# A change to a kernel

A Trainium2 kernel in raw Bass. Each change is traced through the code before it is run; then its result is given, and at the end why.

## The inputs

From the reference program:

~~~python
kernel_name = 'mk_decoder_preln_d1_seqx_r8_05e152'
~~~

The reference program's inputs, by name, type and shape:

~~~text
x: float32 [32, 128, 128]
ctx_1024: float32 [32, 128, 128]
L0_attn_w_qkv: float32 [384, 128]
L0_attn_w_out: float32 [128, 128]
L0_xattn_Wq: float32 [128, 128]
L0_xattn_bq: float32 [128]
L0_xattn_Wk: float32 [128, 128]
L0_xattn_bk: float32 [128]
L0_xattn_Wv: float32 [128, 128]
L0_xattn_bv: float32 [128]
L0_xattn_Wo: float32 [128, 128]
L0_xattn_bo: float32 [128]
L0_ffn_gate_w: float32 [128, 8]
L0_ffn_w1: float32 [8, 128, 512]
L0_ffn_w2: float32 [8, 512, 128]
~~~

## The kernel

This version passes the check below. Parts that the changes do not touch are left out, as marked.

~~~python
import math
import numpy as np
import concourse.bass as bass
from concourse import mybir
P = 128
B = 32
HEADS, HD = 16, 8
BLK = 32
NBLK = P // BLK
G = 4
NG = HEADS // G
WIN = 2 * BLK
PAIRS = HEADS // 2
VC = 2 * HD + 2
SELF_WINDOW, CROSS_WINDOW = 32, 16
SCALE = 1.0 / math.sqrt(HD)
EPS = 1e-5
MASKED = -1e30
E, F, TOPK = 8, 512, 2
FC = F // P
TOKENS = B * P
CAP = TOKENS + P
ROW = P + 4
SLOTS = (TOKENS * TOPK + E * (P - 1)) // P
U = 8
BLOCKS = -(-SLOTS // U) * U
C_IDENT = 0
C_COS = C_IDENT + P
C_SIN = C_COS + 2 * P
C_MASKS = C_SIN + 2 * P
C_HEAD = C_MASKS + 2 * WIN
C_GROUP = C_HEAD + G
C_BEFORE = C_GROUP + NG
C_IOTA = C_BEFORE + P
C_ROWNO = C_IOTA + E
C_REGION = C_ROWNO + 1
C_BLOCKNO = C_REGION + E
C_END = C_BLOCKNO + BLOCKS
KEYS_OF = [(0, None), (0, 1), (2, 1), (2, 3)]
BLOCK_ORDER = (0, 2, 1, 3)
# ... lines 41 to 53 left out
        for slot in range(2):
# ... lines 55 to 73 left out
def build(nc, x_in, ctxT_in, consts_in, wself_in, wcross_in, cols_in, rows_in, gate_in, w1_in, w2_in, out, parts=3):
    from contextlib import ExitStack
    F32, BF16, I32, U32 = mybir.dt.float32, mybir.dt.bfloat16, mybir.dt.int32, mybir.dt.uint32
    ALU, ACT, AX = mybir.AluOpType, mybir.ActivationFunctionType, mybir.AxisListType
    ctx = ExitStack()
    with ctx:
        def sb(name, shape, dt=F32):
            return ctx.enter_context(nc.sbuf_tensor(name, shape, dt))
        def pb(name):
            return ctx.enter_context(nc.psum_tensor(name, [P, 512], F32))
        def sem(name):
            return ctx.enter_context(nc.semaphore(name))
        sent = nc.dram_tensor("sent_rows", [(E + 1) * CAP, ROW], F32, kind="Internal").ap()
        results = nc.dram_tensor("expert_results", [TOPK * TOKENS, P], F32, kind="Internal").ap()
        x = sb("x", [P, B * P])
        consts = sb("consts", [P, C_END])
        wself = sb("wself", [P, 6 * P])
        wcross = sb("wcross", [P, 4 * P])
        cols = sb("cols", [P, 2])
        rows = sb("rows", [P, 2 * P])
        gate = sb("gate", [P, E])
        w1 = sb("w1", [P, E * F])
        w2 = sb("w2", [P, E * F])
        ident_bf = sb("ident_bf", [P, P], BF16)
        minus_ident_bf = sb("minus_ident_bf", [P, P], BF16)
        masks_bf = sb("masks_bf", [P, 2 * WIN], BF16)
        ones_bf = sb("ones_bf", [P, P], BF16)
        before_bf = sb("before_bf", [P, P], BF16)
# ... lines 102 to 110 left out
        turned_cos = sb("turned_cos", [P, 2, P])
        turned_sin = sb("turned_sin", [P, 2, P])
        qk = sb("qk", [P, 2, P])
        q_groups = sb("q_groups", [P, NG, P])
        k_heads = sb("k_heads", [P, G, P + BLK])
        shift = sb("shift", [P, HEADS], BF16)
        probs = sb("probs", [P, HEADS * WIN])
        probsT = sb("probsT", [P, PAIRS, P])
        values = sb("values", [P, 4, NBLK, PAIRS, VC])
        inv_sum = sb("inv_sum", [P, PAIRS, 2])
        att = sb("att", [P, P])
        attT = sb("attT", [P, P])
        p_scores = [pb("p_scores0"), pb("p_scores1")]
        p_probsT = [pb("p_probsT0"), pb("p_probsT1")]
        p_qk, p_v, p_att, p_misc = pb("p_qk"), pb("p_v"), pb("p_att"), pb("p_misc")
# ... lines 126 to 140 left out
        slot_u = sb("slot_u", [P, 4, TOPK], U32)
        result_no = sb("result_no", [P, 2, TOPK])
        pad_row = sb("pad_row", [P, ROW])
        pad_f = sb("pad_f", [P, E + 1])
        pad_u = sb("pad_u", [P, E + 1], U32)
        count_i = sb("count_i", [P, E], I32)
        nblocks_i = sb("nblocks_i", [P, E], I32)
        nblocks = sb("nblocks", [P, E])
# ... lines 149 to 161 left out
        result_at = sb("result_at", [P, U], U32)
        p_gotT, p_hidden, p_y = [p_misc[:, 0:P], p_qk[:, 0:P]], p_scores, [p_att[:, 0:P], p_v[:, 0:P]]
        CH = 4
        back = sb("back", [P, 2, TOPK, CH, P])
        s_x = [sem(f"x_loaded{i}") for i in range(2)]
        s_w = sem("weights_loaded")
        s_moe_w = sem("expert_weights_loaded")
        s_const = sem("constants_made")
        s_zero = sem("buffers_cleared")
# ... lines 171 to 174 left out
        s_qkraw, s_rot, s_qk = sem("qk_in_psum"), sem("rotary_parts"), sem("qk_made")
        s_spread = sem("qk_spread")
        s_scores, s_max, s_shifted = sem("scores_made"), sem("max_made"), sem("scores_shifted")
        s_probs, s_pTraw, s_pT = sem("probs_made"), sem("probsT_in_psum"), sem("probsT_made")
# ... lines 179 to 186 left out
        s_pads, s_padsent, s_table, s_tab = sem("pads_made"), sem("pads_sent"), sem("table_steps"), sem("table_made")
        s_got = [sem(f"rows_got{i}") for i in range(U)]
        s_back = [sem(f"results_sent{i}") for i in range(U)]
        s_gTraw, s_gT, s_up, s_gelu = sem("gotT_in_psum"), sem("gotT_made"), sem("hidden_in_psum"), sem("hidden_made")
        s_w1_now, s_w2_now, s_down, s_y = sem("w1_copied"), sem("w2_copied"), sem("y_in_psum"), sem("y_weighted")
        s_read = [sem(f"results_read{i}") for i in range(2)]
        s_plain = sem("waits_standing_alone")
        s_sum, s_out = sem("results_added"), sem("out_written")
        block = ctx.enter_context(nc.Block())
        def cv(at, n):
            return consts[:, at:at + n]
        def x_of(n):
            return x[:, bass.ts(n, P)]
        ident = cv(C_IDENT, P)
        def key_step(j):
            first, second = KEYS_OF[j]
            at = BLOCK_ORDER.index(first)
            return at, (NBLK if second is None else BLOCK_ORDER.index(second)) - at
        def pair_of_blocks(tile, j):
            at, step = key_step(j)
            n = tile.ndim if hasattr(tile, "ndim") else 2
            if n == 2:
                v = tile.rearrange("p (b k) -> p b k", k=BLK)
                return v[:, at:at + step + 1:step, :]
            v = tile.rearrange("p h (b k) -> p h b k", k=BLK)
            return v[:, :, at:at + step + 1:step, :]
        FIRST = -5
        TURN = 4
        SPAN = [(2, B), (8, B + 5)]
        def steps(eng, kind, step):
            loop_from, last = SPAN[kind]
            turns = (B - 5 - loop_from) // TURN
            for c in range(FIRST, loop_from):
                step(0, c)
            with eng.Fori(0, turns) as h:
                for c in range(loop_from, loop_from + TURN):
                    step(h, c)
            for c in range(loop_from + TURN * turns, last + 1):
                step(0, c)
        def runs(h, c, lead):
            return not isinstance(h, int) or 0 <= c + lead < B
        def wait(eng, s, value):
            if not isinstance(value, int) or value > 0:
                eng.wait_ge(s, value)
        def plain(eng):
            eng.sem_inc(s_plain, 1)
        @block.sync
        def _(sp):
            xv = x_in.rearrange("b s d -> s b d")
            xs = x[:, :].rearrange("p (b d) -> p b d", d=P)
            sp.dma_start(consts[:, :], consts_in).then_inc(s_w, 16)
            sp.dma_start(xs[:, 0:4, :], xv[:, 0:4, :]).then_inc(s_x[0], 16)
            sp.dma_start(wself[:, :], wself_in).then_inc(s_w, 16)
            sp.dma_start(wcross[:, :], wcross_in).then_inc(s_w, 16)
            sp.dma_start(cols[:, :], cols_in).then_inc(s_w, 16)
            sp.dma_start(rows[:, :], rows_in.partition_broadcast(P)).then_inc(s_w, 16)
            sp.dma_start(gate[:, :], gate_in).then_inc(s_w, 16)
            for b in (4, 11, 18, 25):
                sp.dma_start(xs[:, b:b + 7, :], xv[:, b:b + 7, :]).then_inc(s_x[1], 16)
            sp.dma_start(w1[:, :], w1_in).then_inc(s_moe_w, 16)
            sp.dma_start(w2[:, :], w2_in).then_inc(s_moe_w, 16)
            for slot in range(2):
                sp.dma_start(ctxT[:, slot, :], ctxT_in[slot]).then_inc(s_ctx[slot], 16)
            if parts > 1:
              with sp.Fori(1, B // 2) as h:
                for slot in range(2):
                    sp.wait_ge(s_vraw, 2 * h + (B + slot - 1))
                    sp.dma_start(ctxT[:, slot, :], ctxT_in[bass.ds(2 * h + slot, 1)].rearrange("o p t -> (o p) t")).then_inc(s_ctx[slot], 16)
            if parts > 2:
                for slot in range(U):
                    sp.wait_ge(s_back[slot], 16 * BLOCKS // U)
                rv = results.rearrange("(n s) d -> s n d", s=P)
                ov = out.rearrange("b s d -> s b d")
                def read(t):
                    if t >= 2:
                        sp.wait_ge(s_sum, TOPK * (t - 1))
                    for k in range(TOPK):
                        sp.dma_start(back[:, t % 2, k, :, :], rv[:, k * B + t * CH:k * B + (t + 1) * CH, :]).then_inc(s_read[t % 2], 16)
                read(0)
                for t in range(B // CH):
                    if t + 1 < B // CH:
                        read(t + 1)
                    sp.wait_ge(s_sum, TOPK * (t + 1))
                    sp.dma_start(ov[:, t * CH:(t + 1) * CH, :], xs[:, t * CH:(t + 1) * CH, :]).then_inc(s_out, 16)
                sp.wait_ge(s_out, 16 * (B // CH))
            if parts < 3:
                sp.wait_ge(s_res, B * parts)
                sp.dma_start(out.rearrange("b s d -> s b d"), x[:, :].rearrange("p (b d) -> p b d", d=P)).then_inc(s_w, 16)
                sp.wait_ge(s_w, 16 * 7)
        def attention(kind):
            base = B * kind
            own = kind == 0
# ... lines 279 to 282 left out
            def pe_step(h, c):
                def at(lead):
                    return TURN * h + (c + lead)
                def count(lead):
                    return TURN * h + (c + lead + base)
                if runs(h, c, 1):
                    n = count(1)
                    for half in range(2):
                        wait(nc.tensor, s_probs, 2 * n - 1 + half)
                        nc.tensor.matmul(p_scores[half][:, :], ident_bf[:, :],
                                         masks_bf[:, kind * WIN:(kind + 1) * WIN].unsqueeze(1).to_broadcast([P, HEADS // 2, WIN]),
                                         start=True, stop=False, skip_group_check=True)
# ... lines 295 to 344 left out
                if runs(h, c, 2):
                    n = count(2)
                    wait(nc.tensor, s_v, n)
                    src = xnT[:, (c + 2) % 2, :] if own else ctxT[:, (c + 2) % 2, :]
                    for t, j in enumerate((1, 2, 3)):
                        at0, step = key_step(j)
                        for quarter in range(4):
                            pos = at0 + step * (quarter % 2)
                            mm = nc.tensor.matmul(p_v[quarter * BLK:(quarter + 1) * BLK, t * P:(t + 1) * P],
                                                  src[:, pos * BLK:(pos + 1) * BLK], wv, start=True, stop=True)
                    mm.then_inc(s_vraw, 1)
                if runs(h, c, 1):
                    n = count(1)
                    for half in range(2):
                        nc.tensor.wait_ge(s_max, 2 * n + 1 + half)
                        mm = nc.tensor.matmul(p_scores[half][:, :], minus_ident_bf[:, :],
                                              shift[:, half * 8:half * 8 + 8].unsqueeze(2).to_broadcast([P, 8, WIN]),
# ... lines 362 to 391 left out
            def act_step(h, c):
                def count(lead):
                    return TURN * h + (c + lead + base)
# ... lines 395 to 412 left out
                if runs(h, c, 1):
                    n = count(1)
                    for half in range(2):
                        nc.scalar.wait_ge(s_shifted, 2 * n + 1 + half)
                        wait(nc.scalar, s_pTraw, 2 * n - 1 + half)
                        nc.scalar.activation(probs[:, half * 512:half * 512 + 512], p_scores[half][:, :], ACT.Exp, scale=SCALE).then_inc(s_probs, 1)
                if runs(h, c, 3):
                    n = count(3)
                    nc.scalar.wait_ge(s_xTraw, n + 1)
# ... lines 422 to 429 left out
                def count(lead):
                    return TURN * h + (c + lead + base)
# ... lines 432 to 456 left out
            def dve_step(h, c):
                def at(lead):
                    return TURN * h + (c + lead)
                def count(lead):
                    return TURN * h + (c + lead + base)
                norm_now, norm3_now = runs(h, c, 4), not own and runs(h, c, -2)
                if runs(h, c, 1):
                    n = count(1)
                    for half in range(2):
                        nc.vector.wait_ge(s_scores, 2 * n + 1 + half)
                        wait(nc.vector, s_shifted, 2 * n - 1 + half)
                        nc.vector.tensor_reduce(shift[:, half * 8:half * 8 + 8],
                                                    p_scores[half][:, :].rearrange("p (h k) -> p h k", k=WIN), AX.X, ALU.max).then_inc(s_max, 1)
                if runs(h, c, -1):
                    n = count(-1)
                    nc.vector.wait_ge(s_proj, n + 1)
                    if not own:
                        nc.vector.wait_ge(s_bo, n - base + 1)
                    nc.vector.tensor_tensor(x_of(at(-1)), x_of(at(-1)), p_proj, ALU.add).then_inc(s_res, 1)
                if own and runs(h, c, 2):
                    n = count(2)
                    nc.vector.wait_ge(s_qkraw, n + 1)
                    wait(nc.vector, s_spread, n)
                    if True:
                        pq = p_qk[:, :].rearrange("p (t f k) -> p t f k", t=2, f=2)
                        nc.vector.tensor_tensor(turned_cos[:, :, :], pq[:, 0], cv(C_COS, 2 * P).rearrange("p (f k) -> p f k", f=2), ALU.mult)
                        nc.vector.tensor_tensor(turned_sin[:, :, :], pq[:, 1], cv(C_SIN, 2 * P).rearrange("p (f k) -> p f k", f=2), ALU.mult).then_inc(s_rot, 1)
                        nc.vector.wait_ge(s_rot, n + 1)
                        nc.vector.tensor_tensor(qk[:, :, :], turned_cos[:, :, :], turned_sin[:, :, :], ALU.add).then_inc(s_qk, 1)
                if norm_now or norm3_now:
                    n = count(4)
                    nc.vector.wait_ge(s_rstd, n + 1)
# ... lines 489 to 499 left out
                if runs(h, c, 2):
# ... lines 501 to 504 left out
                    if n_is_first(n):
                        nc.vector.wait_ge(s_zero, 3)
                    for t in range(2):
                        lo = t * WIN
                        for j0, j1, n_rows in ((1, NBLK, WIN), (0, 1, BLK)):
                            src_j = 0 if j0 == 0 else j0 - 1
                            src = p_v[lo:lo + n_rows, src_j * P:(src_j + j1 - j0) * P].rearrange(
                                "p (j m t d) -> p j m t d", m=PAIRS, t=2, d=HD)[:, :, :, t, :]
                            dst = values[lo:lo + n_rows, slot, j0:j1, :, t * HD:(t + 1) * HD]
                            if own:
                                a = nc.vector.tensor_copy(dst, src)
                            else:
                                bv = rows[lo:lo + n_rows, 0:P].rearrange("p (m t d) -> p m t d", t=2, d=HD)[:, :, t, :]
                                a = nc.vector.tensor_tensor(dst, src, bv.unsqueeze(1).to_broadcast([n_rows, j1 - j0, PAIRS, HD]), ALU.add)
                    a.then_inc(s_v, 1)
                if runs(h, c, 0):
                    n = count(0)
# ... lines 522 to 529 left out
                if runs(h, c, 5) or (not own and runs(h, c, -1)):
                    n = count(5)
                    wait(nc.vector, s_rstd, n)
                    if runs(h, c, 5):
                        plain(nc.vector)
                        nc.vector.bn_stats(stats[:, 0, :], x_of(at(5))).then_inc(s_stats, 1)
                    if not own and runs(h, c, -1):
                        nc.vector.wait_ge(s_res, count(-1) + 1)
# ... lines 538 to 548 left out
                if not own:
                    route_dve(h, c)
            return pe_step, act_step, pool_step, dve_step
        def n_is_first(n):
            return isinstance(n, int) and n == 0
        CHOOSE_STEPS, PLACE_STEPS = 6, 8
        def choosing(h, c):
            if c % 2 == 0 and runs(h, c, -4):
                return True, TURN // 2 * h + (c - 4) // 2
            return False, None
        def placing(h, c):
            if c % 2 == 1 and runs(h, c, -5):
                return True, TURN // 2 * h + (c - 5) // 2
            return False, None
# ... lines 563 to 582 left out
        def route_bank(eng, h, c):
            now, pair = choosing(h, c)
            if now:
                eng.wait_ge(s_choose, CHOOSE_STEPS * pair + 1)
            now, pair = placing(h, c)
            if now:
                eng.wait_ge(s_begun, pair + 1)
        def route_act(h, c):
            if runs(h, c, -2):
                n = TURN * h + (c - 2)
                nc.scalar.wait_ge(s_x3Traw, n + 1)
                wait(nc.scalar, s_gate, n)
                nc.scalar.copy(x3T[:, :], p_x3T).then_inc(s_x3T, 1)
        def fill_rows(h, c):
            if runs(h, c, -4):
                n = TURN * h + (c - 4)
                t = c % 4
                if not isinstance(h, int) or c - 4 >= 4:
                    nc.scalar.wait_ge(s_sent[t], 32 * h + 32 * ((c - 4) // 4))
                nc.scalar.wait_ge(s_xn3, n + 1)
                nc.scalar.copy(row[:, t, :, 0:P], xn3[:, t:t + 1, :].to_broadcast([P, TOPK, P])).then_inc(s_rows, 1)
        def ratio_act(h, c):
            now, pair = choosing(h, c)
            if now:
                nc.scalar.wait_ge(s_choose, CHOOSE_STEPS * pair + 3)
                wait(nc.scalar, s_place, PLACE_STEPS * pair - PLACE_STEPS + 4)
                for t in range(2):
                    a = nc.scalar.activation(ratio[:, t, :], top[:, t, 0:1], ACT.Exp, bias=top[:, t, 1:2], scale=-1.0)
                a.then_inc(s_ratio, 1)
        def route_pool(h, c):
            if runs(h, c, -6):
                t = (c - 6) % 4
                nc.gpsimd.wait_ge(s_slot, TURN // 2 * h + (c - 6) // 2 + 1)
                nc.gpsimd.wait_ge(s_rows, TURN * h + (c - 6) + 1)
                plain(nc.gpsimd)
                for k in range(TOPK):
                    nc.gpsimd.indirect_dma_start(out=sent, out_offset=bass.IndirectOffsetOnAxis(ap=slot_u[:, t, k:k + 1], axis=0),
                                                 in_=row[:, t, k, :], in_offset=None).then_inc(s_sent[t], 16)
        def route_dve_bank(h, c):
            V = nc.vector
# ... lines 623 to 634 left out
        def route_dve(h, c):
            V = nc.vector
            now, pair = choosing(h, c)
            if now:
                def done(op):
                    op.then_inc(s_choose, 1)
                def needs(j):
                    V.wait_ge(s_choose, CHOOSE_STEPS * pair + j)
                needs(1)
                wait(V, s_ratio, pair)
                plain(V)
                done(V.max(top[:, 0, :], logits[:, 0, :]))
                done(V.max(top[:, 1, :], logits[:, 1, :]))
                needs(3)
                plain(V)
                done(V.max_index(top_at[:, 0, :], top[:, 0, :], logits[:, 0, :]))
                done(V.max_index(top_at[:, 1, :], top[:, 1, :], logits[:, 1, :]))
                needs(5)
                done(V.tensor_copy(top_atf[:, :, :], top_at[:, :, 0:TOPK]))
                needs(6)
                wait(V, s_placed, pair)
                V.tensor_tensor(onehot[:, 0:2 * TOPK, :], cv(C_IOTA, E).unsqueeze(1).to_broadcast([P, 2 * TOPK, E]),
                                top_atf[:, :, :].rearrange("p t k -> p (t k)").unsqueeze(2).to_broadcast([P, 2 * TOPK, E]),
                                ALU.is_equal).then_inc(s_onehot, 1)
            now, pair = placing(h, c)
            if now:
                def done(op):
                    op.then_inc(s_place, 1)
                def needs(j):
                    V.wait_ge(s_place, PLACE_STEPS * pair + j)
                V.wait_ge(s_ratio, pair + 1)
                done(V.tensor_scalar(ratio1[:, :, :], ratio[:, :, :], 1.0, None, ALU.add))
                half = slice((c - 5) % 4, (c - 5) % 4 + 2)
                if not isinstance(h, int) or c - 5 >= 4:
                    for t in range(half.start, half.stop):
                        V.wait_ge(s_sent[t], 32 * h + 32 * ((c - 5) // 4))
                needs(2)
                done(V.reciprocal(row[:, half, 0, P:P + 1], ratio1[:, :, :]))
                needs(3)
                done(V.tensor_tensor(row[:, half, 1, P:P + 1], row[:, half, 0, P:P + 1], ratio[:, :, :], ALU.mult))
                needs(1)
                V.wait_ge(s_onehot, pair + 1)
                done(V.tensor_tensor(mine[:, :, :], place[:, :, :], onehot[:, 0:2 * TOPK, :], ALU.mult))
                done(V.tensor_copy(row[:, half, :, P + 1:P + 2].squeeze(3), result_no[:, :, :]))
                needs(5)
                done(V.tensor_reduce(slot_f[:, :], mine[:, :, :], AX.X, ALU.add))
                needs(6)
                done(V.tensor_scalar(result_no[:, :, :], result_no[:, :, :], float(2 * P), None, ALU.add))
                needs(8)
                V.tensor_copy(slot_u[:, half, :].rearrange("p t k -> p (t k)"), slot_f[:, :]).then_inc(s_slot, 1)
        def route_table():
            V = nc.vector
            count = [0]
            def chain(op):
                op.then_inc(s_table, 1)
                count[0] += 1
                V.wait_ge(s_table, count[0])
            taken = begin[:, :]
            V.wait_ge(s_begun, B // 2)
            chain(V.tensor_scalar(pad_f[:, 0:E], taken, consts[:, C_ROWNO:C_ROWNO + 1], None, ALU.add))
            chain(V.tensor_scalar(pad_f[:, E:E + 1], consts[:, C_ROWNO:C_ROWNO + 1], float(E * CAP), None, ALU.add))
            V.tensor_copy(pad_u[:, :], pad_f[:, :]).then_inc(s_pads, 1)
            chain(V.tensor_tensor(nblocks[:, :], taken, cv(C_REGION, E), ALU.subtract))
            chain(V.tensor_scalar(count_i[:, :], nblocks[:, :], float(P - 1), None, ALU.add))
            chain(V.tensor_scalar(nblocks_i[:, :], count_i[:, :], 7, None, ALU.arith_shift_right))
            chain(V.tensor_copy(ends[:, 0, :], nblocks_i[:, :]))
            for s_, step in enumerate((1, 2, 4)):
                V.tensor_copy(ends[:, s_ + 1, 0:step], ends[:, s_, 0:step])
                chain(V.tensor_tensor(ends[:, s_ + 1, step:E], ends[:, s_, step:E], ends[:, s_, 0:E - step], ALU.add))
            chain(V.tensor_scalar(skip[:, :], ends[:, 0, :], -float(P), float(CAP), ALU.mult, ALU.add))
            number = cv(C_BLOCKNO, BLOCKS)
            chain(V.tensor_tensor(past[:, :, :], number.unsqueeze(2).to_broadcast([P, BLOCKS, E]),
                                  ends[:, 3:4, :].to_broadcast([P, BLOCKS, E]), ALU.is_ge))
            chain(V.tensor_reduce(block_f[:, 0, :], past[:, :, :], AX.X, ALU.add))
            chain(V.tensor_scalar(block_f[:, 0, :], block_f[:, 0, :], float(E - 1), float(F), ALU.min, ALU.mult))
            chain(V.tensor_tensor(past[:, :, :], past[:, :, :], skip[:, :].unsqueeze(1).to_broadcast([P, BLOCKS, E]), ALU.mult))
            chain(V.tensor_reduce(block_f[:, 1, :], past[:, :, :], AX.X, ALU.add))
            chain(V.scalar_tensor_tensor(out=block_f[:, 1, :], in0=number, scalar=float(P), in1=block_f[:, 1, :], op0=ALU.mult, op1=ALU.add))
            chain(V.tensor_scalar(block_f[:, 1, :], block_f[:, 1, :], float(E * CAP), None, ALU.min))
            V.tensor_copy(block_tab[:, :, :], block_f[:, :, :]).then_inc(s_tab, 1)
        LEAD = 6
        def expert_steps(eng, step):
            loop_from = U + 1
            turns = (BLOCKS - LEAD - loop_from) // U
            cols = {}
            for c in range(-2, loop_from):
                step(0, c, cols)
            with eng.Fori(0, turns) as h:
                cols = {}
                for c in range(loop_from, loop_from + U):
                    step(h, c, cols)
            cols = {}
            for c in range(loop_from + U * turns, BLOCKS + 1):
                step(0, c, cols)
        def block_there(h, c, lead):
            return not isinstance(h, int) or 0 <= c + lead < BLOCKS
        def table_at(which, i):
            return block_tab[0:1, which, bass.ds(i, 1)]
# ... lines 733 to 756 left out
        def read_rows(h, c, lead, n):
            slot = (c + lead) % U
            if not isinstance(h, int) or c + lead >= U:
                nc.scalar.wait_ge(s_y, n + lead + 1 - U)
            first = nc.scalar.value_load(table_at(1, n + lead), min_val=0, max_val=E * CAP)
            nc.scalar.dma_start(got[:, slot, :], sent[bass.ds(first, P), :]).then_inc(s_got[slot], 16)
# ... lines 763 to 779 left out
            def col(lead):
                if c + lead not in cols:
                    cols[c + lead] = nc.vector.value_load(table_at(0, n + lead), min_val=0, max_val=(E - 1) * F)
                return cols[c + lead]
# ... lines 784 to 808 left out
        kinds = [attention(0), attention(1)]
        @block.tensor
        def _(pe):
            pe.wait_ge(s_w, 16 * 6)
            pe.wait_ge(s_const, 6)
            pe.wait_ge(s_zero, 4)
            for k in range(min(parts, 2)):
                steps(pe, k, kinds[k][0])
            if parts > 2:
                pe.wait_ge(s_slot, B // 2)
                expert_steps(pe, expert_pe)
        @block.scalar
        def _(act):
            for k in range(min(parts, 2)):
                steps(act, k, kinds[k][1])
            if parts > 2:
                act.wait_ge(s_tab, 1)
                for slot in range(4):
                    act.wait_ge(s_sent[slot], 16 * TOPK * B // 4)
                act.wait_ge(s_padsent, 16 * (E + 1))
                expert_steps(act, expert_act)
        @block.gpsimd
        def _(pool):
            nc.gpsimd.memset(k_heads[:, :, :], 0.0).then_inc(s_zero, 1)
            pool.wait_ge(s_w, 16 * 6)
            pool.wait_ge(s_const, 8)
            pool.wait_ge(s_zero, 4)
            for k in range(min(parts, 2)):
                steps(pool, k, kinds[k][2])
            if parts > 2:
                pool.wait_ge(s_pads, 2)
                for e in range(E + 1):
                    nc.gpsimd.indirect_dma_start(out=sent, out_offset=bass.IndirectOffsetOnAxis(ap=pad_u[:, e:e + 1], axis=0),
                                                 in_=pad_row[:, :], in_offset=None).then_inc(s_padsent, 16)
                expert_steps(pool, expert_pool)
        @block.vector
        def _(dve):
            dve.wait_ge(s_w, 16 * 6)
            nc.vector.tensor_copy(ident_bf[:, :], ident).then_inc(s_const, 1)
            nc.vector.tensor_scalar(minus_ident_bf[:, :], ident, -1.0, None, ALU.mult).then_inc(s_const, 1)
            nc.vector.tensor_copy(masks_bf[:, :], cv(C_MASKS, 2 * WIN)).then_inc(s_const, 1)
            nc.vector.memset(eps[:, :], EPS).then_inc(s_const, 1)
            nc.vector.memset(minus_half[:, :], -0.5).then_inc(s_const, 1)
            nc.vector.memset(ones_bf[:, :], 1.0).then_inc(s_const, 1)
            nc.vector.tensor_copy(before_bf[:, :], cv(C_BEFORE, P)).then_inc(s_const, 1)
            nc.vector.memset(onehot[:, 2 * TOPK:, :], 0.0).then_inc(s_const, 1)
            nc.vector.memset(values[:, :, :, :, :], 0.0).then_inc(s_zero, 1)
            dve.wait_ge(s_zero, 2)
            every = values[:, :, :, :, :].rearrange("p s j m v -> p (s j m) v")
            nc.vector.memset(every[0:WIN, :, 2 * HD:2 * HD + 1], 1.0).then_inc(s_zero, 1)
            nc.vector.memset(every[WIN:P, :, 2 * HD + 1:VC], 1.0).then_inc(s_zero, 1)
            nc.vector.memset(mean_var[:, :, :], 1.0)
            nc.vector.memset(row[:, :, :, P + 2:ROW], 0.0)
            nc.vector.memset(pad_row[:, :], 0.0).then_inc(s_pads, 1)
            nc.vector.tensor_copy(begin[:, :], cv(C_REGION, E)).then_inc(s_const, 1)
            rowno = consts[:, C_ROWNO:C_ROWNO + 1]
            for t in range(2):
                for k in range(TOPK):
                    nc.vector.tensor_scalar(result_no[:, t, k:k + 1], rowno, float(k * TOKENS + t * P), None, ALU.add).then_inc(s_const, 1)
            dve.wait_ge(s_pads, 1)
            nc.vector.tensor_scalar(pad_row[:, P + 1:P + 2], rowno, float(TOPK * TOKENS), None, ALU.add).then_inc(s_const, 1)
            dve.wait_ge(s_const, 14)
            dve.wait_ge(s_x[0], 16)
            dve.wait_ge(s_x[1], 64)
            for k in range(min(parts, 2)):
                steps(dve, k, kinds[k][3])
            if parts > 2:
                route_table()
                dve.wait_ge(s_moe_w, 32)
                dve.wait_ge(s_tab, 1)
                expert_steps(dve, expert_dve)
                for t in range(B // CH):
                    dve.wait_ge(s_read[t % 2], 32 * (t // 2 + 1))
                    for k in range(TOPK):
                        part = x[:, t * CH * P:(t + 1) * CH * P].rearrange("p (b d) -> p b d", d=P)
                        if k:
                            dve.wait_ge(s_sum, TOPK * t + k)
                        nc.vector.tensor_tensor(part, part, back[:, t % 2, k, :, :], ALU.add).then_inc(s_sum, 1)
def laid_out(i):
    f = lambda a: np.asarray(a)
    qkv, wo = f(i["L0_attn_w_qkv"]), f(i["L0_attn_w_out"])
    half = np.arange(P).reshape(HEADS, 2, HD // 2)[:, ::-1].reshape(-1)
    q, k, v = qkv[0:P], qkv[P:2 * P], qkv[2 * P:]
    order = np.concatenate([np.arange(b * BLK, (b + 1) * BLK) for b in BLOCK_ORDER])
    c = np.ascontiguousarray
    return {
        "x_in": c(f(i["x"])),
        "ctxT_in": c(f(i["ctx_1024"])[:, order].transpose(0, 2, 1)),
        "consts_in": shape_constants(),
        "wself_in": c(np.concatenate([q.T, q[half].T, k.T, k[half].T, v.T, wo.T], axis=1)),
        "wcross_in": c(np.concatenate([f(i["L0_xattn_W" + s]).T for s in "qkvo"], axis=1)),
        "cols_in": c(np.stack([f(i["L0_xattn_bq"]), f(i["L0_xattn_bk"])], axis=1)),
        "rows_in": c(np.concatenate([f(i["L0_xattn_bv"]), f(i["L0_xattn_bo"])])),
        "gate_in": c(f(i["L0_ffn_gate_w"])),
        "w1_in": c(f(i["L0_ffn_w1"]).transpose(1, 0, 2).reshape(P, E * F)),
        "w2_in": c(f(i["L0_ffn_w2"]).reshape(E, FC, P, P).transpose(2, 0, 1, 3).reshape(P, E * F)),
    }
def kernel(**inputs):
    import concourse.bacc as _bacc
    from concourse.bass_utils import run_bass_kernel_spmd as _run
    nc = _bacc.Bacc("TRN2", target_bir_lowering=False, num_devices=1)
    arrays = laid_out(inputs)
    args = [nc.dram_tensor(n, a.shape, mybir.dt.from_np(a.dtype), kind="ExternalInput").ap() for n, a in arrays.items()]
    out = nc.dram_tensor("out", (B, P, P), mybir.dt.float32, kind="ExternalOutput").ap()
    build(nc, *args, out)
    r = _run(nc, [arrays], core_ids=[0])
    return r.results[0]["out"]
~~~

## The check

Each version is built for the chip and then run in the instruction-level simulator with its race detector on. The run must end, and the outputs must be finite and agree with the reference within bounds. A version can fail by a data race, a semaphore race, a deadlock, NaN or inf, wrong values, a read of memory that it has not written, or a refusal by the build. The simulator fills memory that was never written with NaN and refuses most reads of bytes that still belong to an earlier tile. The race detector takes semaphore waits and drains, with what follows from them, as order. Queue order serves between TensorE's matmuls and transposes, except in the row-tile case below; on another engine it does not order a compute instruction's write after an earlier compute instruction's read, whatever the distance. It also counts as data races, when nothing orders them, two engines on one PSUM bank and 32-partition quadrant, reads included; two matmuls from different row tiles of one tiling mode into one bank and quadrant; and two Pool instructions in which different Q7 cores both read or both write the same 16 partitions, the cores being counted from each operand's start partition. A wait on an engine's compute instruction covers its earlier compute instructions. Most reads of SBUF or PSUM bytes last written under another tensor's name are refused, padding included.

## Change 1, to the kernel above

~~~diff
--- before.py
+++ after.py
@@ -114,6 +114,8 @@
         q_groups = sb("q_groups", [P, NG, P])
         k_heads = sb("k_heads", [P, G, P + BLK])
         shift = sb("shift", [P, HEADS], BF16)
+        peak = sb("peak", [P, HEADS])
+        lowered = sb("lowered", [P, HEADS, WIN])
         probs = sb("probs", [P, HEADS * WIN])
         probsT = sb("probsT", [P, PAIRS, P])
         values = sb("values", [P, 4, NBLK, PAIRS, VC])
@@ -141,8 +143,7 @@
         slot_u = sb("slot_u", [P, 4, TOPK], U32)
         result_no = sb("result_no", [P, 2, TOPK])
         pad_row = sb("pad_row", [P, ROW])
-        pad_f = sb("pad_f", [P, E + 1])
-        pad_u = sb("pad_u", [P, E + 1], U32)
+        region_end = sb("region_end", [P, E], I32)
         count_i = sb("count_i", [P, E], I32)
         nblocks_i = sb("nblocks_i", [P, E], I32)
         nblocks = sb("nblocks", [P, E])
@@ -162,9 +163,9 @@
         result_at = sb("result_at", [P, U], U32)
         p_gotT, p_hidden, p_y = [p_misc[:, 0:P], p_qk[:, 0:P]], p_scores, [p_att[:, 0:P], p_v[:, 0:P]]
         CH = 4
-        back = sb("back", [P, 2, TOPK, CH, P])
+        back = sb("back", [P, B // CH, TOPK, CH, P])
         s_x = [sem(f"x_loaded{i}") for i in range(2)]
-        s_w = sem("weights_loaded")
+        s_consts, s_wself, s_w = sem("constants_loaded"), sem("self_weights_loaded"), sem("weights_loaded")
         s_moe_w = sem("expert_weights_loaded")
         s_const = sem("constants_made")
         s_zero = sem("buffers_cleared")
@@ -189,7 +190,7 @@
         s_back = [sem(f"results_sent{i}") for i in range(U)]
         s_gTraw, s_gT, s_up, s_gelu = sem("gotT_in_psum"), sem("gotT_made"), sem("hidden_in_psum"), sem("hidden_made")
         s_w1_now, s_w2_now, s_down, s_y = sem("w1_copied"), sem("w2_copied"), sem("y_in_psum"), sem("y_weighted")
-        s_read = [sem(f"results_read{i}") for i in range(2)]
+        s_read = [sem(f"results_read{i}") for i in range(B // CH)]
         s_plain = sem("waits_standing_alone")
         s_sum, s_out = sem("results_added"), sem("out_written")
         block = ctx.enter_context(nc.Block())
@@ -230,49 +231,47 @@
                 eng.wait_ge(s, value)
         def plain(eng):
             eng.sem_inc(s_plain, 1)
+        def send_pads(eng, experts):
+            eng.wait_ge(s_pads, 3)
+            for e in experts:
+                first = eng.value_load(region_end[0:1, e:e + 1], min_val=e * CAP, max_val=(e + 1) * CAP - P)
+                eng.dma_start(sent[bass.ds(first, P), :], pad_row[:, :]).then_inc(s_padsent, 16)
         @block.sync
         def _(sp):
             xv = x_in.rearrange("b s d -> s b d")
             xs = x[:, :].rearrange("p (b d) -> p b d", d=P)
-            sp.dma_start(consts[:, :], consts_in).then_inc(s_w, 16)
             sp.dma_start(xs[:, 0:4, :], xv[:, 0:4, :]).then_inc(s_x[0], 16)
-            sp.dma_start(wself[:, :], wself_in).then_inc(s_w, 16)
-            sp.dma_start(wcross[:, :], wcross_in).then_inc(s_w, 16)
-            sp.dma_start(cols[:, :], cols_in).then_inc(s_w, 16)
-            sp.dma_start(rows[:, :], rows_in.partition_broadcast(P)).then_inc(s_w, 16)
-            sp.dma_start(gate[:, :], gate_in).then_inc(s_w, 16)
+            sp.dma_start(wself[:, :], wself_in).then_inc(s_wself, 16)
             for b in (4, 11, 18, 25):
                 sp.dma_start(xs[:, b:b + 7, :], xv[:, b:b + 7, :]).then_inc(s_x[1], 16)
             sp.dma_start(w1[:, :], w1_in).then_inc(s_moe_w, 16)
             sp.dma_start(w2[:, :], w2_in).then_inc(s_moe_w, 16)
             for slot in range(2):
                 sp.dma_start(ctxT[:, slot, :], ctxT_in[slot]).then_inc(s_ctx[slot], 16)
+            sp.wait_ge(s_pads, 2)
+            sp.dma_start(sent[E * CAP:E * CAP + P, :], pad_row[:, :]).then_inc(s_padsent, 16)
             if parts > 1:
               with sp.Fori(1, B // 2) as h:
                 for slot in range(2):
                     sp.wait_ge(s_vraw, 2 * h + (B + slot - 1))
                     sp.dma_start(ctxT[:, slot, :], ctxT_in[bass.ds(2 * h + slot, 1)].rearrange("o p t -> (o p) t")).then_inc(s_ctx[slot], 16)
             if parts > 2:
+                send_pads(sp, range(E // 2))
                 for slot in range(U):
                     sp.wait_ge(s_back[slot], 16 * BLOCKS // U)
                 rv = results.rearrange("(n s) d -> s n d", s=P)
                 ov = out.rearrange("b s d -> s b d")
-                def read(t):
-                    if t >= 2:
-                        sp.wait_ge(s_sum, TOPK * (t - 1))
+                for t in range(B // CH):
                     for k in range(TOPK):
-                        sp.dma_start(back[:, t % 2, k, :, :], rv[:, k * B + t * CH:k * B + (t + 1) * CH, :]).then_inc(s_read[t % 2], 16)
-                read(0)
+                        sp.dma_start(back[:, t, k, :, :], rv[:, k * B + t * CH:k * B + (t + 1) * CH, :]).then_inc(s_read[t], 16)
                 for t in range(B // CH):
-                    if t + 1 < B // CH:
-                        read(t + 1)
                     sp.wait_ge(s_sum, TOPK * (t + 1))
                     sp.dma_start(ov[:, t * CH:(t + 1) * CH, :], xs[:, t * CH:(t + 1) * CH, :]).then_inc(s_out, 16)
                 sp.wait_ge(s_out, 16 * (B // CH))
             if parts < 3:
                 sp.wait_ge(s_res, B * parts)
                 sp.dma_start(out.rearrange("b s d -> s b d"), x[:, :].rearrange("p (b d) -> p b d", d=P)).then_inc(s_w, 16)
-                sp.wait_ge(s_w, 16 * 7)
+                sp.wait_ge(s_w, 16 * 5)
         def attention(kind):
             base = B * kind
             own = kind == 0
@@ -288,7 +287,7 @@
                 if runs(h, c, 1):
                     n = count(1)
                     for half in range(2):
-                        wait(nc.tensor, s_probs, 2 * n - 1 + half)
+                        wait(nc.tensor, s_shifted if n_of_self(n) else s_probs, 2 * n - 1 + half)
                         nc.tensor.matmul(p_scores[half][:, :], ident_bf[:, :],
                                          masks_bf[:, kind * WIN:(kind + 1) * WIN].unsqueeze(1).to_broadcast([P, HEADS // 2, WIN]),
                                          start=True, stop=False, skip_group_check=True)
@@ -346,14 +345,13 @@
                     n = count(2)
                     wait(nc.tensor, s_v, n)
                     src = xnT[:, (c + 2) % 2, :] if own else ctxT[:, (c + 2) % 2, :]
-                    for t, j in enumerate((1, 2, 3)):
-                        at0, step = key_step(j)
+                    for v in range(2):
                         for quarter in range(4):
-                            pos = at0 + step * (quarter % 2)
-                            mm = nc.tensor.matmul(p_v[quarter * BLK:(quarter + 1) * BLK, t * P:(t + 1) * P],
+                            pos = BLOCK_ORDER.index(2 * v + quarter % 2)
+                            mm = nc.tensor.matmul(p_v[quarter * BLK:(quarter + 1) * BLK, v * P:(v + 1) * P],
                                                   src[:, pos * BLK:(pos + 1) * BLK], wv, start=True, stop=True)
                     mm.then_inc(s_vraw, 1)
-                if runs(h, c, 1):
+                if not own and runs(h, c, 1):
                     n = count(1)
                     for half in range(2):
                         nc.tensor.wait_ge(s_max, 2 * n + 1 + half)
@@ -415,7 +413,9 @@
                     for half in range(2):
                         nc.scalar.wait_ge(s_shifted, 2 * n + 1 + half)
                         wait(nc.scalar, s_pTraw, 2 * n - 1 + half)
-                        nc.scalar.activation(probs[:, half * 512:half * 512 + 512], p_scores[half][:, :], ACT.Exp, scale=SCALE).then_inc(s_probs, 1)
+                        nc.scalar.activation(probs[:, half * 512:half * 512 + 512],
+                                             lowered[:, half * 8:half * 8 + 8, :].rearrange("p h k -> p (h k)") if own else p_scores[half][:, :],
+                                             ACT.Exp, scale=SCALE).then_inc(s_probs, 1)
                 if runs(h, c, 3):
                     n = count(3)
                     nc.scalar.wait_ge(s_xTraw, n + 1)
@@ -459,30 +459,40 @@
                     return TURN * h + (c + lead)
                 def count(lead):
                     return TURN * h + (c + lead + base)
+                def turn_qk(h, c):
+                    if not runs(h, c, 2):
+                        return
+                    n = count(2)
+                    nc.vector.wait_ge(s_qkraw, n + 1)
+                    wait(nc.vector, s_spread, n)
+                    pq = p_qk[:, :].rearrange("p (t f k) -> p t f k", t=2, f=2)
+                    nc.vector.tensor_tensor(turned_cos[:, :, :], pq[:, 0], cv(C_COS, 2 * P).rearrange("p (f k) -> p f k", f=2), ALU.mult)
+                    nc.vector.tensor_tensor(turned_sin[:, :, :], pq[:, 1], cv(C_SIN, 2 * P).rearrange("p (f k) -> p f k", f=2), ALU.mult).then_inc(s_rot, 1)
+                    nc.vector.wait_ge(s_rot, n + 1)
+                    nc.vector.tensor_tensor(qk[:, :, :], turned_cos[:, :, :], turned_sin[:, :, :], ALU.add).then_inc(s_qk, 1)
                 norm_now, norm3_now = runs(h, c, 4), not own and runs(h, c, -2)
+                if own and not runs(h, c, 1):
+                    turn_qk(h, c)
                 if runs(h, c, 1):
                     n = count(1)
                     for half in range(2):
+                        if own and half == 1:
+                            turn_qk(h, c)
                         nc.vector.wait_ge(s_scores, 2 * n + 1 + half)
                         wait(nc.vector, s_shifted, 2 * n - 1 + half)
-                        nc.vector.tensor_reduce(shift[:, half * 8:half * 8 + 8],
+                        nc.vector.tensor_reduce((peak if own else shift)[:, half * 8:half * 8 + 8],
                                                     p_scores[half][:, :].rearrange("p (h k) -> p h k", k=WIN), AX.X, ALU.max).then_inc(s_max, 1)
+                        if own:
+                            nc.vector.wait_ge(s_max, 2 * n + 1 + half)
+                            wait(nc.vector, s_probs, 2 * n - 1 + half)
+                            nc.vector.tensor_tensor(lowered[:, half * 8:half * 8 + 8, :], p_scores[half][:, :].rearrange("p (h k) -> p h k", k=WIN),
+                                                    peak[:, half * 8:half * 8 + 8].unsqueeze(2).to_broadcast([P, 8, WIN]), ALU.subtract).then_inc(s_shifted, 1)
                 if runs(h, c, -1):
                     n = count(-1)
                     nc.vector.wait_ge(s_proj, n + 1)
                     if not own:
                         nc.vector.wait_ge(s_bo, n - base + 1)
                     nc.vector.tensor_tensor(x_of(at(-1)), x_of(at(-1)), p_proj, ALU.add).then_inc(s_res, 1)
-                if own and runs(h, c, 2):
-                    n = count(2)
-                    nc.vector.wait_ge(s_qkraw, n + 1)
-                    wait(nc.vector, s_spread, n)
-                    if True:
-                        pq = p_qk[:, :].rearrange("p (t f k) -> p t f k", t=2, f=2)
-                        nc.vector.tensor_tensor(turned_cos[:, :, :], pq[:, 0], cv(C_COS, 2 * P).rearrange("p (f k) -> p f k", f=2), ALU.mult)
-                        nc.vector.tensor_tensor(turned_sin[:, :, :], pq[:, 1], cv(C_SIN, 2 * P).rearrange("p (f k) -> p f k", f=2), ALU.mult).then_inc(s_rot, 1)
-                        nc.vector.wait_ge(s_rot, n + 1)
-                        nc.vector.tensor_tensor(qk[:, :, :], turned_cos[:, :, :], turned_sin[:, :, :], ALU.add).then_inc(s_qk, 1)
                 if norm_now or norm3_now:
                     n = count(4)
                     nc.vector.wait_ge(s_rstd, n + 1)
@@ -505,17 +515,18 @@
                     if n_is_first(n):
                         nc.vector.wait_ge(s_zero, 3)
                     for t in range(2):
-                        lo = t * WIN
-                        for j0, j1, n_rows in ((1, NBLK, WIN), (0, 1, BLK)):
-                            src_j = 0 if j0 == 0 else j0 - 1
-                            src = p_v[lo:lo + n_rows, src_j * P:(src_j + j1 - j0) * P].rearrange(
-                                "p (j m t d) -> p j m t d", m=PAIRS, t=2, d=HD)[:, :, :, t, :]
-                            dst = values[lo:lo + n_rows, slot, j0:j1, :, t * HD:(t + 1) * HD]
-                            if own:
-                                a = nc.vector.tensor_copy(dst, src)
-                            else:
-                                bv = rows[lo:lo + n_rows, 0:P].rearrange("p (m t d) -> p m t d", t=2, d=HD)[:, :, t, :]
-                                a = nc.vector.tensor_tensor(dst, src, bv.unsqueeze(1).to_broadcast([n_rows, j1 - j0, PAIRS, HD]), ALU.add)
+                        for key_slot in range(2):
+                            lo = t * WIN + key_slot * BLK
+                            for v in range(2):
+                                js = [j for j in range(NBLK) if KEYS_OF[j][key_slot] == 2 * v + key_slot]
+                                src = p_v[lo:lo + BLK, v * P:(v + 1) * P].rearrange("p (m t d) -> p m t d", t=2, d=HD)[:, :, t, :]
+                                src = src.unsqueeze(1).to_broadcast([BLK, len(js), PAIRS, HD])
+                                dst = values[lo:lo + BLK, slot, js[0]:js[-1] + 1, :, t * HD:(t + 1) * HD]
+                                if own:
+                                    a = nc.vector.tensor_copy(dst, src)
+                                else:
+                                    bv = rows[lo:lo + BLK, 0:P].rearrange("p (m t d) -> p m t d", t=2, d=HD)[:, :, t, :]
+                                    a = nc.vector.tensor_tensor(dst, src, bv.unsqueeze(1).to_broadcast([BLK, len(js), PAIRS, HD]), ALU.add)
                     a.then_inc(s_v, 1)
                 if runs(h, c, 0):
                     n = count(0)
@@ -531,6 +542,8 @@
                     n = count(5)
                     wait(nc.vector, s_rstd, n)
                     if runs(h, c, 5):
+                        if own and isinstance(h, int) and c == -1:
+                            nc.vector.wait_ge(s_x[1], 64)
                         plain(nc.vector)
                         nc.vector.bn_stats(stats[:, 0, :], x_of(at(5))).then_inc(s_stats, 1)
                     if not own and runs(h, c, -1):
@@ -549,6 +562,8 @@
                 if not own:
                     route_dve(h, c)
             return pe_step, act_step, pool_step, dve_step
+        def n_of_self(n):
+            return (n.max_val if not isinstance(n, int) else n) <= B
         def n_is_first(n):
             return isinstance(n, int) and n == 0
         CHOOSE_STEPS, PLACE_STEPS = 6, 8
@@ -691,9 +706,7 @@
                 V.wait_ge(s_table, count[0])
             taken = begin[:, :]
             V.wait_ge(s_begun, B // 2)
-            chain(V.tensor_scalar(pad_f[:, 0:E], taken, consts[:, C_ROWNO:C_ROWNO + 1], None, ALU.add))
-            chain(V.tensor_scalar(pad_f[:, E:E + 1], consts[:, C_ROWNO:C_ROWNO + 1], float(E * CAP), None, ALU.add))
-            V.tensor_copy(pad_u[:, :], pad_f[:, :]).then_inc(s_pads, 1)
+            V.tensor_copy(region_end[:, :], taken).then_inc(s_pads, 1)
             chain(V.tensor_tensor(nblocks[:, :], taken, cv(C_REGION, E), ALU.subtract))
             chain(V.tensor_scalar(count_i[:, :], nblocks[:, :], float(P - 1), None, ALU.add))
             chain(V.tensor_scalar(nblocks_i[:, :], count_i[:, :], 7, None, ALU.arith_shift_right))
@@ -809,19 +822,30 @@
         kinds = [attention(0), attention(1)]
         @block.tensor
         def _(pe):
-            pe.wait_ge(s_w, 16 * 6)
+            pe.wait_ge(s_consts, 16)
+            pe.wait_ge(s_wself, 16)
             pe.wait_ge(s_const, 6)
             pe.wait_ge(s_zero, 4)
             for k in range(min(parts, 2)):
+                if k == 1:
+                    pe.wait_ge(s_w, 16 * 4)
                 steps(pe, k, kinds[k][0])
             if parts > 2:
                 pe.wait_ge(s_slot, B // 2)
                 expert_steps(pe, expert_pe)
         @block.scalar
         def _(act):
+            act.dma_start(consts[:, :], consts_in).then_inc(s_consts, 16)
+            act.dma_start(wcross[:, :], wcross_in).then_inc(s_w, 16)
+            act.dma_start(cols[:, :], cols_in).then_inc(s_w, 16)
+            act.dma_start(rows[:, :], rows_in.partition_broadcast(P)).then_inc(s_w, 16)
+            act.dma_start(gate[:, :], gate_in).then_inc(s_w, 16)
             for k in range(min(parts, 2)):
+                if k == 1:
+                    act.wait_ge(s_w, 16 * 4)
                 steps(act, k, kinds[k][1])
             if parts > 2:
+                send_pads(act, range(E // 2, E))
                 act.wait_ge(s_tab, 1)
                 for slot in range(4):
                     act.wait_ge(s_sent[slot], 16 * TOPK * B // 4)
@@ -830,27 +854,20 @@
         @block.gpsimd
         def _(pool):
             nc.gpsimd.memset(k_heads[:, :, :], 0.0).then_inc(s_zero, 1)
-            pool.wait_ge(s_w, 16 * 6)
+            pool.wait_ge(s_consts, 16)
             pool.wait_ge(s_const, 8)
             pool.wait_ge(s_zero, 4)
             for k in range(min(parts, 2)):
+                if k == 1:
+                    pool.wait_ge(s_w, 16 * 4)
                 steps(pool, k, kinds[k][2])
             if parts > 2:
-                pool.wait_ge(s_pads, 2)
-                for e in range(E + 1):
-                    nc.gpsimd.indirect_dma_start(out=sent, out_offset=bass.IndirectOffsetOnAxis(ap=pad_u[:, e:e + 1], axis=0),
-                                                 in_=pad_row[:, :], in_offset=None).then_inc(s_padsent, 16)
                 expert_steps(pool, expert_pool)
         @block.vector
         def _(dve):
-            dve.wait_ge(s_w, 16 * 6)
-            nc.vector.tensor_copy(ident_bf[:, :], ident).then_inc(s_const, 1)
-            nc.vector.tensor_scalar(minus_ident_bf[:, :], ident, -1.0, None, ALU.mult).then_inc(s_const, 1)
-            nc.vector.tensor_copy(masks_bf[:, :], cv(C_MASKS, 2 * WIN)).then_inc(s_const, 1)
             nc.vector.memset(eps[:, :], EPS).then_inc(s_const, 1)
             nc.vector.memset(minus_half[:, :], -0.5).then_inc(s_const, 1)
             nc.vector.memset(ones_bf[:, :], 1.0).then_inc(s_const, 1)
-            nc.vector.tensor_copy(before_bf[:, :], cv(C_BEFORE, P)).then_inc(s_const, 1)
             nc.vector.memset(onehot[:, 2 * TOPK:, :], 0.0).then_inc(s_const, 1)
             nc.vector.memset(values[:, :, :, :, :], 0.0).then_inc(s_zero, 1)
             dve.wait_ge(s_zero, 2)
@@ -860,6 +877,11 @@
             nc.vector.memset(mean_var[:, :, :], 1.0)
             nc.vector.memset(row[:, :, :, P + 2:ROW], 0.0)
             nc.vector.memset(pad_row[:, :], 0.0).then_inc(s_pads, 1)
+            dve.wait_ge(s_consts, 16)
+            nc.vector.tensor_copy(ident_bf[:, :], ident).then_inc(s_const, 1)
+            nc.vector.tensor_scalar(minus_ident_bf[:, :], ident, -1.0, None, ALU.mult).then_inc(s_const, 1)
+            nc.vector.tensor_copy(masks_bf[:, :], cv(C_MASKS, 2 * WIN)).then_inc(s_const, 1)
+            nc.vector.tensor_copy(before_bf[:, :], cv(C_BEFORE, P)).then_inc(s_const, 1)
             nc.vector.tensor_copy(begin[:, :], cv(C_REGION, E)).then_inc(s_const, 1)
             rowno = consts[:, C_ROWNO:C_ROWNO + 1]
             for t in range(2):
@@ -869,8 +891,9 @@
             nc.vector.tensor_scalar(pad_row[:, P + 1:P + 2], rowno, float(TOPK * TOKENS), None, ALU.add).then_inc(s_const, 1)
             dve.wait_ge(s_const, 14)
             dve.wait_ge(s_x[0], 16)
-            dve.wait_ge(s_x[1], 64)
             for k in range(min(parts, 2)):
+                if k == 1:
+                    dve.wait_ge(s_w, 16 * 4)
                 steps(dve, k, kinds[k][3])
             if parts > 2:
                 route_table()
@@ -878,12 +901,12 @@
                 dve.wait_ge(s_tab, 1)
                 expert_steps(dve, expert_dve)
                 for t in range(B // CH):
-                    dve.wait_ge(s_read[t % 2], 32 * (t // 2 + 1))
+                    dve.wait_ge(s_read[t], 16 * TOPK)
                     for k in range(TOPK):
                         part = x[:, t * CH * P:(t + 1) * CH * P].rearrange("p (b d) -> p b d", d=P)
                         if k:
                             dve.wait_ge(s_sum, TOPK * t + k)
-                        nc.vector.tensor_tensor(part, part, back[:, t % 2, k, :, :], ALU.add).then_inc(s_sum, 1)
+                        nc.vector.tensor_tensor(part, part, back[:, t, k, :, :], ALU.add).then_inc(s_sum, 1)
 def laid_out(i):
     f = lambda a: np.asarray(a)
     qkv, wo = f(i["L0_attn_w_qkv"]), f(i["L0_attn_w_out"])
~~~

### Trace

1. The diff, hunk by hunk.
- Buffers: adds `peak` [P,16] and `lowered` [P,16,64]; `pad_f`/`pad_u` become `region_end` [P,8] I32; `back` grows from 2 to 8 slots.
- Semaphores: `s_w` splits into `s_consts`, `s_wself` and `s_w`; `s_read` goes from 2 to 8.
- `send_pads`: waits `s_pads` 3, loads a row number from `region_end`, sends `pad_row` into `sent`, increments `s_padsent`.
- Sync: fewer weight loads; a wait on `s_pads` 2 plus one pad DMA before the ctxT loop; `send_pads` for experts 0-3; all reads of `results` issued up front.
- PE: in self attention the mask matmul waits `s_shifted` instead of `s_probs`; `p_v` takes two column groups instead of three; the shift matmul is only for cross attention.
- Act: Exp reads `lowered` in self attention.
- DVE: `turn_qk` moves; subtract into `lowered`; the copy into `values` is rewritten; `s_x[1]` wait moves.
- `n_of_self` is added; `route_table` writes `region_end`.
- Engine starts: waits split, Act issues loads and experts 4-7, Pool loses its pad sends, DVE constants are reordered; the final adds use `back[:, t]`.

2. Space. `back` goes from 8192 to 32768 bytes per partition; `lowered` adds 4096 and `peak` 64. The printed large tensors sum to roughly 124 KB after the change (x, w1, w2 at 16384 each, `back` 32768, `values` 9216, `probs` and `probsT` 4096 each, and smaller ones). The total cannot be formed because declarations are left out, but the printed part is far below the roughly 208 KiB usable.

3. Weight semaphores. Act issues wcross, cols, rows, gate: four increments of 16 on `s_w`, matching `16 * 4`. `s_consts` and `s_wself` each get one 16. PE, Pool, DVE and Act wait 64 before k == 1. Every wait is for the full total, so partial completions cannot satisfy it. This closes.

4. `s_const` order. New order: eps 1, minus_half 2, ones 3, onehot 4, ident 5, minus_ident 6, masks 7, before 8, begin 9, four `result_no` 10-13, pad column 14. PE still waits only 6, which no longer covers `masks_bf`. Question: can PE read `masks_bf` early? Its first use is lead 1 at c = -1. Batch 0 must first be normalised and transposed, and `bn_stats` follows `dve.wait_ge(s_const, 14)` on DVE. The PE waits on that chain are in left-out lines, so this stays likely closed rather than proved. Pool's wait for 8 covers `before_bf`.

5. `s_x[1]`. Own steps run c = -5..1 with integer h. Lead 5 at c = -5..-2 touches batches 0-3, covered by `s_x[0]`. At c = -1 the batch is 4, and `nc.vector.wait_ge(s_x[1], 64)` stands before `bn_stats`. The four DMAs sum to 64, so this closes.

6. `values`. `KEYS_OF` slot 0 holds 0,0,2,2; slot 1 holds None,1,1,3. For slot 0, v=0 gives js [0,1] and v=1 gives [2,3]. For slot 1, v=0 gives [1,2] and v=1 gives [3]. PE puts block `2 * v + quarter % 2` in quarter rows, agreeing with `lo = t * WIN + key_slot * BLK`. The block j=0, slot 1 keeps its cleared zeros. The mapping is right.

7. Self attention softmax. DVE writes `peak`, waits `s_max` 2n+1+half, then waits `s_probs` 2n-1+half before overwriting that half of `lowered`. For n=0 the latter is -1 and 0, skipped; for n=5 it is 9 and 10, the previous batch's Exp of each half. Exp waits `s_shifted` 2n+1+half. The next mask matmul waits `s_shifted` 2n-1+half, after the last DVE read of that bank. At n=32 (first cross batch), `n_of_self` gives true and the waits are 63 and 64, the last self subtracts. It holds on the printed lines.

8. `s_pads`. Question: how many increments exist, and when? First: `nc.vector.memset(pad_row[:, :], 0.0).then_inc(s_pads, 1)`, value 1. The pad column reads `nc.vector.tensor_scalar(pad_row[:, P + 1:P + 2], ...).then_inc(s_const, 1)`, a context line that still increments `s_const`; step 4 needs it there, since `dve.wait_ge(s_const, 14)` has exactly 14 increments with it. Second: `V.tensor_copy(region_end[:, :], taken).then_inc(s_pads, 1)` in `route_table`, value 2. No other printed increment exists. A hidden early one would have let the earlier Pool wait of 2 pass before `pad_u` was written, which the passing version cannot have had.

9. Consequence on sync. `sp.wait_ge(s_pads, 2)` stands before `with sp.Fori(1, B // 2)`. Value 2 comes only after all DVE steps of both kinds, and after `V.wait_ge(s_begun, B // 2)`. Before that wait, sync loads only `ctxT` slots 0 and 1, cross batches 0 and 1. The Fori is the only writer of ctxT for cross batches 2..31, starting at h = 1 with `s_vraw` 33. Cross batch 2 needs its new ctxT (`s_ctx`, whose consumer waits are in left-out lines). If those waits hold it, PE and DVE stop near batch 2, `s_begun` never reaches 16, `route_table` never runs and sync never leaves its wait.

10. Consequence independent of hidden lines. `send_pads` begins with `eng.wait_ge(s_pads, 3)` on sync and on Act. The greatest value is 2, so even if the attention finished, Act would stop there for ever, never reaching `act.wait_ge(s_tab, 1)` or `expert_steps`. Sync never reads `results` or writes `out`.

11. Remaining places. `s_padsent` would need 16*(E+1) = 144: one DMA from sync early, four from sync, four from Act, nine in all, so that count agrees. `back` at 8 slots with `s_read[t]` waiting 32 has two DMAs per semaphore. The bounds of `region_end` fit `max_val` by CAP = 4096 + 128. These never get to matter.

12. Could another failure come earlier? A race over `masks_bf` (step 4) is ordered if the unseen xn chain waits as expected. `n.max_val` is a builder attribute that printed lines do not settle. Neither is shown to fail. The stop is certain on every schedule: sync waits for 2, which depends on data that sync itself must load, and the wait for 3 has no third increment. The forecast is that the run hangs during cross attention.

Verdict before the run: it deadlocks (chance of passing: 2 in 100).

### Result

The version deadlocked.

~~~text
DeadlockException: Deadlock detected!
simulate(): machine quiescent with 9 timeline(s) still parked — deadlock:
  Core 0: PE waits for SP, SP waits for DVE, DVE waits for PE.
  The program has branches, so an instruction said to be still to come may never run.
  Core 0: PE is stuck at I-1469 (Matmult, kernel.py:327): ctx_loaded0 (Sem108) is 16 and must be >= 32. SP I-78 (DMACopy, kernel.py:257) would add 16, but comes 5 instructions after I-63, where SP is stuck.
  Core 0: SP is stuck at I-63 (DMACopy, kernel.py:252): pads_made (Sem154) is 1 and must be >= 2. DVE I-8612 (TensorCopy, kernel.py:709) would add 1, but comes 814 instructions after I-7238, where DVE is stuck.
  Core 0: DVE is stuck at I-7238 (EventSemaphore, just before kernel.py:529): v_in_psum (Sem128) is 34 and must be >= 35. PE I-1490 (Matmult, kernel.py:351) would add 1, but comes 18 instructions after I-1469, where PE is stuck; 17 more instructions would add to it.
  Core 0: ACT is stuck at I-4393 (EventSemaphore, just before kernel.py:402): qk_in_psum (Sem118) is 34 and must be >= 35. PE I-1469 (Matmult, kernel.py:327) would add 1, but PE is stuck at it; 17 more instructions would add to it.
  Core 0: PL is stuck at I-5847 (EventSemaphore, just before kernel.py:436): qk_made (Sem120) is 34 and must be >= 35. ACT I-4395 (Activation, kernel.py:403) would add 1, but comes 2 instructions after I-4393, where ACT is stuck; 17 more instructions would add to it.
~~~

## Trying a fix

Steps 8 to 10 found this: SP is stuck at `pads_made` 1, needing 2, because the `pad_row` column still increments `s_const`. That column must give `s_pads` its second increment, leaving `region_end` the third; DVE's `s_const` wait then drops to 13.

~~~diff
--- before.py
+++ after.py
@@ -889,6 +889,6 @@
                     nc.vector.tensor_scalar(result_no[:, t, k:k + 1], rowno, float(k * TOKENS + t * P), None, ALU.add).then_inc(s_const, 1)
             dve.wait_ge(s_pads, 1)
-            nc.vector.tensor_scalar(pad_row[:, P + 1:P + 2], rowno, float(TOPK * TOKENS), None, ALU.add).then_inc(s_const, 1)
-            dve.wait_ge(s_const, 14)
+            nc.vector.tensor_scalar(pad_row[:, P + 1:P + 2], rowno, float(TOPK * TOKENS), None, ALU.add).then_inc(s_pads, 1)
+            dve.wait_ge(s_const, 13)
             dve.wait_ge(s_x[0], 16)
             for k in range(min(parts, 2)):
~~~

SP passes its wait for 2 once `pad_row` is complete, before attention ends, and can reload `ctxT`. `region_end` then supplies 3 for both `send_pads` calls. The constants keep exactly 13 increments, and the waits for 6 and 8 are untouched. The new risk is a left-out wait for 14 on `s_const`, or a fault in the pad sends, expert part or final reads, none of which the failing run reached. The printed counts agree there, so passing is likely. Chance of passing: 87 in 100.

The patched version passed the check.

The pass confirms that the second and third `s_pads` increments now arrive and that 13 `s_const` increments meet the lowered wait; the patched version was not run on a chip. The patch cures the fault and keeps the whole change. SP's early wait now depends only on start-up work. No other printed place needs mending. The pad sends, expert part and final reads passed together, so none is proven alone.

## Why change 1 failed

A wait needs an increment that can be reached without work that the waiting engine issues later. The rule comes from the code and the message. A chip would hang too, since the Trainium skill lists unsatisfiable semaphore waits as a cause of hangs.

Before the change, the other printed `s_pads` wait besides DVE's own was Pool's, placed after attention and met by the `pad_u` copy, so no attention input depended on it.

The trace in hindsight. The forecast was right. Step 8 decided it by counting the `s_pads` increments. Step 9 gave the cycle that the message reports, and step 10 the missing third increment, a wait that the failing run did not reach.

Step 9 rested on left-out `s_ctx` waits. The message settles them: PE stands at `ctx_loaded0`, needing 32, with `v_in_psum` at 34, which is cross batch 2 as named.

Step 4's chain before `masks_bf` rested on left-out lines, and step 12 left `n.max_val` open. The patched version keeps both as they were and passed, race detector included, so neither was a fault under this check.

To carry over. When a change raises or moves waits on a semaphore, list every increment in program order, check that the highest wait has one, and check that the increment meeting an early wait does not depend on work the waiting engine issues later.
